# A change to a kernel

A Trainium2 kernel in Tile for eight cores. Each change is traced through the code before it is run; then its result is given, and at the end why.

## The kernel

This version passes the check below. Lines that stand in the diff are not repeated here, as marked.

~~~python
import numpy as np
import concourse.bass as bass
import concourse.tile as tile
from concourse import mybir
F32 = mybir.dt.float32
BF16 = mybir.dt.bfloat16
AF = mybir.ActivationFunctionType
OP = mybir.AluOpType
AX = mybir.AxisListType
H = 16
Q = 56
KV = 1500
NB = 2
ROWS = ("core_a", "core_b", "hbm")
GROUP = [list(range(8))]
def input_shard_spec():
    return {
        "x": (ROWS, None, None),
        "ctx_1024": (ROWS, None, None),
    }
def kernel(tc: tile.TileContext, ins: dict, outs: list) -> None:
    nc = tc.nc
    ins = {k: v[tuple(slice(None) for _ in v.shape)] for k, v in ins.items()}
    out = outs[0][:, :, :]
    pe, act, dve, pool = nc.tensor, nc.scalar, nc.vector, nc.gpsimd
    ident_d = nc.inline_tensor(np.eye(128, dtype=np.float32))
    with (
# ... lines 28 to 35 stand in the diff
            return W.tile(shape, dt, name=name)
        ctxn = wt("ctxn", [128, NB, 12, 130])
        wk = wt("wk", [128, H * 128])
        wv = wt("wv", [128, H * 128])
        wq = wt("wq", [128, 2, H * 128])
# ... lines 41 to 96 stand in the diff
            pool.affine_select(
                out=mask[64 * b : 64 * b + 64, :],
                in_=mask[64 * b : 64 * b + 64, :],
                pattern=[[-1, Q]],
                compare_op=OP.is_ge,
                fill=-3.0e38,
                base=0,
                channel_multiplier=1,
            )
        epsk = wt("epsk", [128, 1], F32)
        dve.memset(epsk[:], 128.0 * 1e-5)
        eps1 = wt("eps1", [128, 1], F32)
        dve.memset(eps1[:], 1e-5)
        g2 = wt("g2", [128, 1], F32)
        dve.tensor_mul(g2[:], gg[:, 0:1], gg[:, 1:2])
        bf = wt("bf", [128, 3, 2], F32)
# ... lines 113 to 135 stand in the diff
                    )
        qT = wt("qT", [128, 2, 128])
        kT = wt("kT", [128, 2, 128])
        for m in range(2):
            dve.tensor_scalar(qT[:, m, :], qk_ps[:, m, :], bf[:, 0, m : m + 1], 0.25, op0=OP.add, op1=OP.mult)
            dve.tensor_scalar(kT[:, m, :], qk_ps[:, 2 + m, :], bf[:, 1, m : m + 1], None, op0=OP.add)
        kbd = wt("kbd", [128, 2, NB, 8, Q])
        for m in range(2):
            for b in range(NB):
                pool.tensor_mul(
                    kbd[:, m, b],
                    kT[:, m, 64 * b : 64 * b + Q].unsqueeze(1).to_broadcast([128, 8, Q]),
                    bd8[:].unsqueeze(2).to_broadcast([128, 8, Q]),
# ... lines 149 to 161 stand in the diff
                v_ps[:].rearrange("p (g r d) -> p g r d", g=8, r=2),
                bd2[:].unsqueeze(1).unsqueeze(3).to_broadcast([112, 8, 2, 16]),
            )
# ... lines 165 to 171 stand in the diff
                    lhsT=qT[:, m, 64 * b : 64 * b + 64],
                    rhs=kbd[:, m, b],
                    start=True,
                    stop=True,
                )
            dve.tensor_add(
                s_sb[:, 8 * m : 8 * m + 8, :],
                s_ps[:],
                mask[:].unsqueeze(1).to_broadcast([128, 8, Q]),
# ... lines 181 to 199 stand in the diff
                    y_ps[64 * b : 64 * b + 64, 32 * g : 32 * g + 32],
                    lhsT=pT[:, g, 64 * b : 64 * b + 64],
                    rhs=vbd[b][:, g],
                    start=True,
                    stop=True,
                )
        y = wt("y", [128, H, 16])
# ... lines 207 to 219 stand in the diff
        def layernorm(r, dst, p0, n):
            st = S.tile([128, 6], F32, name="st", tag="st")
            mv = S.tile([128, 2], F32, name="mv", tag="mv")
            rstd = S.tile([128, 1], F32, name="rstd", tag="rstd")
            sl = slice(p0, p0 + n)
            dve.bn_stats(st[sl], r)
            dve.bn_aggr(mv[sl], st[sl])
            lt = S.tile([128, 1], F32, name="lt", tag="lt")
            act.activation(lt[sl], mv[sl, 1:2], AF.Ln, bias=eps1[sl])
            act.activation(rstd[sl], lt[sl], AF.Exp, scale=-0.5)
            dve.tensor_scalar(dst, r, mv[sl, 0:1], rstd[sl], op0=OP.subtract, op1=OP.mult)
        r1 = wt("r1", [128, 256], F32)
        dve.tensor_add(r1[:], o_ps[:], x_in[:])
        x1 = wt("x1", [128, 256], F32)
# ... lines 234 to 240 stand in the diff
        for c in range(2):
            dve.tensor_copy(
                x1T[:, c], x1t_ps[:, c, :].rearrange("p (b q) -> p b q", b=NB)[:, :, 0:Q]
# ... lines 244 to 257 stand in the diff
                    pe.matmul(
                        q_ps[:, i, :],
                        lhsT=wq[:, c, 128 * h : 128 * h + 128],
                        rhs=x1T[:, c],
                        start=(c == 0),
                        stop=(c == 1),
# ... lines 264 to 270 stand in the diff
            qh = S.tile([128, 4, NB * Q], BF16, name="qh", tag="qh")
            dve.scalar_tensor_tensor(
                qh[:].rearrange("p a b -> p (a b)"),
                q_ps[:].rearrange("p a b -> p (a b)"),
                g2[:],
                rq[:],
# ... lines 277 to 283 stand in the diff
                dve.tensor_copy(qp[:, b, 4 * g : 4 * g + 4, :], qp_ps[:, :, b, :])
# ... lines 285 to 460 stand in the diff
            cc.remote_dma_broadcast_einops(every[:], final[:], remote_sem=recv, repeat="R p f -> S p R f")
            cc.wait_inc(recv, 16, acquire=[every[:]])
        o4 = out.rearrange("(r b) i e -> b i r e", b=NB)
        for b in range(NB):
            nc.sync.dma_start(o4[b], every[64 * b : 64 * b + Q])
~~~

## The check

Each version is built for the chip and then run in the instruction-level simulator with its race detector on. The run must end, and the outputs must be finite and agree with the reference within bounds. A version can fail by a data race, a semaphore race, a deadlock, NaN or inf, wrong values, a read of memory that it has not written, or a refusal by the build. The simulator fills memory that was never written with NaN and refuses most reads of bytes that still belong to an earlier tile. Tile gives a tile its slot at its first write; tiles of one tag take their slots in the order in which the code first writes them, while other ready work may be reordered; a deadlock over slots is found when the kernel is built.

## Change 1, to the kernel above

~~~diff
--- before.py
+++ after.py
@@ -28,8 +28,8 @@
         nc.allow_low_precision(reason="0/1 tables"),
         tc.sbuf_pool(name="w", bufs=1) as W,
         tc.sbuf_pool(name="work", bufs=2) as S,
-        tc.psum_pool(name="kp", bufs=2) as KP,
-        tc.psum_pool(name="av", bufs=3) as AV,
+        tc.psum_pool(name="kp", bufs=5) as KP,
+        tc.psum_pool(name="av", bufs=2) as AV,
         tc.psum_pool(name="ss", bufs=1) as SSP,
     ):
         def wt(name, shape, dt=BF16):
@@ -41,56 +41,66 @@
         wo = wt("wo", [128, H, 256])
         p1n = wt("p1n", [128, 8, 256])
         p2n = wt("p2n", [128, 2, 1024])
-        sq_w = wt("sq_w", [128, 2, H, 16])
-        sk_w = wt("sk_w", [128, 2, H, 16])
-        sv_w = wt("sv_w", [128, 2, H, 16])
+        sq_w = wt("sq_w", [128, H, 2, 16])
+        sk_w = wt("sk_w", [128, H, 2, 16])
+        sv_w = wt("sv_w", [128, H, 2, 16])
         so_w = wt("so_w", [128, 2, 256])
         x_in = wt("x_in", [128, 256])
         bqkv = wt("bqkv", [128, 3, 2])
         gg = wt("gg", [128, 2])
         rows = wt("rows", [1, 256 + 1024 + 256])
-        ctx = ins["ctx_1024"]
+        act.preload_act_table_set("natural_log_exp_and_others")
         dve.memset(x_in[:], 0.0)
-        for b in range(NB):
-            nc.sync.dma_start(ctxn[0:125, b, :, 0:128], ctx[b].rearrange("(p t) c -> p t c", t=12))
-            if b == 0:
-                nc.sync.dma_start(wk[:], ins["L0_xattn_Wk"])
-        for b in range(NB):
-            nc.scalar.dma_start(x_in[64 * b : 64 * b + Q, :], ins["x"][b])
-        for w_, nm in ((sq_w, "L0_attn_Wq"), (sk_w, "L0_attn_Wk"), (sv_w, "L0_attn_Wv")):
-            for c in range(2):
-                nc.gpsimd.dma_start(
-                    w_[:, c], ins[nm][:, 128 * c : 128 * c + 128, :].rearrange("h p d -> p h d")
-                )
+        cx = [ins["ctx_1024"][b].rearrange("(p t) c -> p t c", t=12) for b in range(NB)]
+        def ld_ctx(eng, b, k):
+            eng.dma_start(ctxn[0:125, b, 4 * k : 4 * k + 4, 0:128], cx[b][:, 4 * k : 4 * k + 4, :])
+        def ld_row(eng, nm, a, n):
+            eng.dma_start(rows[:, a : a + n], ins[nm].rearrange("(o e) -> o e", o=1))
+        sp = nc.sync
+        ld_ctx(sp, 0, 0)
+        sp.dma_start(wk[:, 0:1024], ins["L0_xattn_Wk"][:, 0:1024])
+        for b in range(NB):
+            act.dma_start(x_in[64 * b : 64 * b + Q, :], ins["x"][b])
+        for w_, nm, eng in (
+            (sq_w, "L0_attn_Wq", act),
+            (sk_w, "L0_attn_Wk", pool),
+            (sv_w, "L0_attn_Wv", pool),
+        ):
+            eng.dma_start(w_[:], ins[nm].rearrange("h (p j) d -> p h j d", j=2))
+        ld_ctx(sp, 0, 1)
+        sp.dma_start(wk[:, 1024:2048], ins["L0_xattn_Wk"][:, 1024:2048])
         for i, nm in enumerate(("L0_attn_bq", "L0_attn_bk", "L0_attn_bv")):
-            nc.gpsimd.dma_start(
+            pool.dma_start(
                 bqkv[:, i, :], ins[nm].rearrange("h d -> (h d)").rearrange("(c p) -> p c", p=128)
             )
-        nc.sync.dma_start(so_w[:], ins["L0_attn_Wo"].rearrange("(c p) e -> p c e", p=128))
-        nc.gpsimd.dma_start(rows[:, 0:256], ins["L0_attn_bo"].rearrange("(o e) -> o e", o=1))
-        nc.gpsimd.dma_start(rows[:, 256:1280], ins["L0_ffn_proj1_bias"].rearrange("(o e) -> o e", o=1))
-        nc.gpsimd.dma_start(rows[:, 1280:1536], ins["L0_ffn_proj2_bias"].rearrange("(o e) -> o e", o=1))
-        nc.gpsimd.dma_start(gg[:, 0:1], ins["L0_xattn_gq"].rearrange("(p o) -> p o", o=1))
-        nc.gpsimd.dma_start(gg[:, 1:2], ins["L0_xattn_gk"].rearrange("(p o) -> p o", o=1))
-        nc.sync.dma_start(wq[:], ins["L0_xattn_Wq"].rearrange("(c p) n -> p c n", p=128))
-        nc.sync.dma_start(wv[:], ins["L0_xattn_Wv"])
-        nc.sync.dma_start(wo[:], ins["L0_xattn_Wo"].rearrange("(h p) e -> p h e", p=128))
-        nc.sync.dma_start(p1n[:], ins["L0_ffn_proj1"].rearrange("(j p) e -> p j e", p=128))
-        nc.sync.dma_start(p2n[:], ins["L0_ffn_proj2"].rearrange("(c p) n -> p c n", p=128))
-        ident_f = wt("ident_f", [128, 128], F32)
+        ld_ctx(sp, 0, 2)
+        sp.dma_start(so_w[:], ins["L0_attn_Wo"].rearrange("(c p) e -> p c e", p=128))
+        sp.dma_start(wq[:], ins["L0_xattn_Wq"].rearrange("(c p) n -> p c n", p=128))
+        ld_row(pool, "L0_attn_bo", 0, 256)
+        pool.dma_start(gg[:, 0:1], ins["L0_xattn_gq"].rearrange("(p o) -> p o", o=1))
+        pool.dma_start(gg[:, 1:2], ins["L0_xattn_gk"].rearrange("(p o) -> p o", o=1))
+        for k in range(3):
+            ld_ctx(sp, 1, k)
+        ld_row(pool, "L0_ffn_proj1_bias", 256, 1024)
+        ld_row(pool, "L0_ffn_proj2_bias", 1280, 256)
+        sp.dma_start(p1n[:], ins["L0_ffn_proj1"].rearrange("(j p) e -> p j e", p=128))
+        sp.dma_start(p2n[:], ins["L0_ffn_proj2"].rearrange("(c p) n -> p c n", p=128))
+        sp.dma_start(wv[:], ins["L0_xattn_Wv"])
+        sp.dma_start(wo[:], ins["L0_xattn_Wo"].rearrange("(h p) e -> p h e", p=128))
+        def band(t, n, width):
+            pool.memset(t, 1.0)
+            for base, cm, st in ((0, 1, -width), (width - 1, -1, width)):
+                pool.affine_select(
+                    out=t, in_=t, pattern=[[st, n]], compare_op=OP.is_ge, fill=0.0, base=base, channel_multiplier=cm
+                )
         ident = wt("ident", [128, 128])
-        nc.sync.dma_start(ident_f[:], ident_d[:, :])
-        dve.tensor_copy(ident[:], ident_f[:])
+        band(ident[:], 128, 1)
         ones = wt("ones", [128, 128])
         dve.memset(ones[:], 1.0)
         bd8 = wt("bd8", [128, 8])
-        dve.tensor_reduce(
-            bd8[:], ident_f[:].rearrange("p (h d) -> p h d", d=16), axis=AX.X, op=OP.add
-        )
+        band(bd8[:], 8, 16)
         bd2 = wt("bd2", [112, 2])
-        dve.tensor_reduce(
-            bd2[:], ident_f[0:112, 0:112].rearrange("p (h d) -> p h d", d=56), axis=AX.X, op=OP.add
-        )
+        band(bd2[:], 2, 56)
         mask = wt("mask", [128, Q], F32)
         pool.memset(mask[:], 0.0)
         for b in range(NB):
@@ -113,23 +123,27 @@
         dve.tensor_copy(bf[:], bqkv[:])
         for b in range(NB):
             pool.memset(ctxn[0:125, b, :, 128:129], 1.0)
+        x2b = wt("x2b", [128, 256])
+        pool.memset(x2b[:], 0.0)
+        x2 = wt("x2", [128, 256], F32)
+        pool.memset(x2[:], 0.0)
         def rsqrt(dst, src, bias, scale=1.0, pre=None):
             tmp = S.tile([dst.shape[0], int(np.prod(dst.shape[1:]))], F32, name="ln_tmp", tag="ln_tmp")
             t = tmp[:]
             act.activation(t, src, AF.Ln, bias=bias, scale=scale)
             act.activation(dst, t, AF.Exp, scale=-0.5)
         xT = wt("xT", [128, 2, 128])
-        tp = AV.tile([128, 2, 128], BF16, name="tp", tag="av")
+        tp = KP.tile([128, 2, 128], BF16, name="tp", tag="kp")
         for c in range(2):
-            pe.transpose(tp[:, c, :], x_in[:, 128 * c : 128 * c + 128], ident[:])
+            pe.transpose(tp[:, c, :], x_in[:].rearrange("t (p j) -> t j p", j=2)[:, c, :], ident[:])
         dve.tensor_copy(xT[:], tp[:])
-        qk_ps = AV.tile([128, 4, 128], F32, name="qk_ps", tag="av")
+        qk_ps = KP.tile([128, 4, 128], F32, name="qk_ps", tag="kp")
         for i, w_ in enumerate((sq_w, sk_w)):
             for m in range(2):
                 for c in range(2):
                     pe.matmul(
                         qk_ps[:, 2 * i + m, :],
-                        lhsT=w_[:, c, 8 * m : 8 * m + 8, :],
+                        lhsT=w_[:, 8 * m : 8 * m + 8, c, :],
                         rhs=xT[:, c, :],
                         start=(c == 0),
                         stop=(c == 1),
@@ -149,13 +163,13 @@
                 )
         vbd = []
         for b in range(NB):
-            v_ps = AV.tile([112, 256], F32, name="v_ps", tag="av")
+            v_ps = KP.tile([112, 256], F32, name="v_ps", tag="kp")
             for c in range(2):
                 xd = S.tile([128, 2, Q], BF16, name="xd", tag="xd", bufs=4)
                 pool.tensor_copy(
                     xd[:], xT[:, c, 64 * b : 64 * b + Q].unsqueeze(1).to_broadcast([128, 2, Q])
                 )
-                pe.matmul(v_ps[:], lhsT=xd[:], rhs=sv_w[:, c], start=(c == 0), stop=(c == 1))
+                pe.matmul(v_ps[:], lhsT=xd[:], rhs=sv_w[:, :, c, :], start=(c == 0), stop=(c == 1))
             vb = wt(f"vbd{b}", [112, 8, 2, 16])
             dve.tensor_mul(
                 vb[:],
@@ -165,7 +179,7 @@
             vbd.append(vb)
         s_sb = wt("s_sb", [128, H, Q], F32)
         for m in range(2):
-            s_ps = AV.tile([128, 8, Q], F32, name="s_ps", tag="av")
+            s_ps = KP.tile([128, 8, Q], F32, name="s_ps", tag="kp")
             for b in range(NB):
                 pe.matmul(
                     s_ps[64 * b : 64 * b + 64],
@@ -181,19 +195,19 @@
             )
         mx = wt("mx", [128, H], F32)
         dve.tensor_reduce(mx[:], s_sb[:], axis=AX.X, op=OP.max)
-        dve.tensor_sub(s_sb[:], s_sb[:], mx[:].unsqueeze(2).to_broadcast([128, H, Q]))
+        pool.tensor_sub(s_sb[:], s_sb[:], mx[:].unsqueeze(2).to_broadcast([128, H, Q]))
         prob = wt("prob", [128, H, Q])
         act.activation(prob[:], s_sb[:], AF.Exp)
         sm = wt("sm", [128, H], F32)
         dve.tensor_reduce(sm[:], prob[:], axis=AX.X, op=OP.add)
         rs = wt("rs", [128, H], F32)
         dve.reciprocal(rs[:], sm[:])
-        pt_ps = AV.tile([112, 8, 128], BF16, name="pt_ps", tag="av")
+        pt_ps = KP.tile([112, 8, 128], BF16, name="pt_ps", tag="kp")
         for g in range(8):
             pe.transpose(pt_ps[:, g, :], prob[:, 2 * g : 2 * g + 2, :], ident[:])
         pT = wt("pTs", [112, 8, 128])
         act.copy(pT[:], pt_ps[:])
-        y_ps = AV.tile([128, 256], F32, name="y_ps", tag="av")
+        y_ps = KP.tile([128, 256], F32, name="y_ps", tag="kp")
         for b in range(NB):
             for g in range(8):
                 pe.matmul(
@@ -207,13 +221,13 @@
         dve.tensor_mul(
             y[:], y_ps[:].rearrange("p (h d) -> p h d", h=H), rs[:].unsqueeze(2).to_broadcast([128, H, 16])
         )
-        yt_ps = AV.tile([128, 2, 128], BF16, name="yt_ps", tag="av")
+        yt_ps = KP.tile([128, 2, 128], BF16, name="yt_ps", tag="kp")
         yT = wt("yT", [128, 2, 128])
         for m in range(2):
             pe.transpose(yt_ps[:, m, :], y[:, 8 * m : 8 * m + 8, :], ident[:])
         for m in range(2):
             dve.tensor_scalar(yT[:, m, :], yt_ps[:, m, :], bf[:, 2, m : m + 1], None, op0=OP.add)
-        o_ps = AV.tile([128, 256], F32, name="o_ps", tag="av")
+        o_ps = KP.tile([128, 256], F32, name="o_ps", tag="kp")
         for m in range(2):
             pe.matmul(o_ps[:], lhsT=yT[:, m, :], rhs=so_w[:, m, :], start=(m == 0), stop=False)
         pe.matmul(o_ps[:], lhsT=ones[0:1, :], rhs=rows[:, 0:256], start=False, stop=True)
@@ -234,7 +248,7 @@
         layernorm(r1[:], x1[:], 0, 128)
         x1b = wt("x1b", [128, 256])
         pool.tensor_copy(x1b[:], x1[:])
-        x1t_ps = AV.tile([128, 2, 128], BF16, name="x1t_ps", tag="av")
+        x1t_ps = KP.tile([128, 2, 128], BF16, name="x1t_ps", tag="kp")
         for c in range(2):
             pe.transpose(x1t_ps[:, c, :], x1b[:, 128 * c : 128 * c + 128], ident[:])
         x1T = wt("x1T", [128, 2, NB, Q])
@@ -244,14 +258,14 @@
             )
         wkT = wt("wkT", [128, H, 128])
         for g in range(2):
-            t_ps = AV.tile([128, 8, 128], BF16, name="t_ps", tag="av")
+            t_ps = KP.tile([128, 8, 128], BF16, name="t_ps", tag="kp")
             for i in range(8):
                 h = 8 * g + i
                 pe.transpose(t_ps[:, i, :], wk[:, 128 * h : 128 * h + 128], ident[:])
             dve.tensor_copy(wkT[:, 8 * g : 8 * g + 8, :], t_ps[:])
         qp = wt("qp", [128, NB, H, Q])
         for g in range(4):
-            q_ps = AV.tile([128, 4, NB * Q], F32, name="q_ps", tag="av")
+            q_ps = KP.tile([128, 4, NB * Q], F32, name="q_ps", tag="kp")
             for i in range(4):
                 h = 4 * g + i
                 for c in range(2):
@@ -264,7 +278,7 @@
                     )
             qs = S.tile([128, 4 * NB * Q], BF16, name="qs", tag="qs")
             act.activation(qs[:], q_ps[:].rearrange("p a b -> p (a b)"), AF.Square)
-            m_ps = AV.tile([128, 4 * NB * Q], F32, name="m_ps", tag="av")
+            m_ps = KP.tile([128, 4 * NB * Q], F32, name="m_ps", tag="kp")
             pe.matmul(m_ps[:], lhsT=ones[:], rhs=qs[:], start=True, stop=True)
             rq = S.tile([128, 4 * NB * Q], F32, name="rq", tag="rq")
             rsqrt(rq[:], m_ps[:], eps1[:], scale=1.0 / 128)
@@ -277,7 +291,7 @@
                 op0=OP.mult,
                 op1=OP.mult,
             )
-            qp_ps = AV.tile([128, 4, NB, Q], F32, name="qp_ps", tag="av")
+            qp_ps = KP.tile([128, 4, NB, Q], F32, name="qp_ps", tag="kp")
             for i in range(4):
                 pe.matmul(qp_ps[:, i], lhsT=wkT[:, 4 * g + i, :], rhs=qh[:, i, :], start=True, stop=True)
             for b in range(NB):
@@ -285,176 +299,225 @@
         ctxT = wt("ctxT", [128, NB, KV + 4])
         for b in range(NB):
             pool.memset(ctxT[:, b, KV : KV + 4], 0.0)
-            for g in range(2):
-                c_ps = KP.tile([128, 6, 128], BF16, name="c_ps", tag="kp")
-                for i in range(6):
-                    pe.transpose(c_ps[:, i, 0:125], ctxn[0:125, b, 6 * g + i, 0:128], ident[0:125, 0:125])
-                dst = ctxT[:, b, 750 * g : 750 * g + 750].rearrange("p (t k) -> p t k", t=6)
-                if g == 0:
-                    dve.tensor_copy(dst, c_ps[:, :, 0:125])
-                else:
-                    act.copy(dst, c_ps[:, :, 0:125])
-        def ffn_weights():
-            p1T = wt("p1T", [128, 2, 1024])
-            p2T = wt("p2T", [128, 8, 256])
-            for c in range(2):
-                t_ps = AV.tile([128, 8, 128], BF16, name="t_ps", tag="av")
-                for j in range(8):
-                    pe.transpose(t_ps[:, j, :], p1n[:, j, 128 * c : 128 * c + 128], ident[:])
-                dve.tensor_copy(p1T[:, c, :], t_ps[:].rearrange("p a b -> p (a b)"))
-                t_ps = AV.tile([128, 8, 128], BF16, name="t_ps", tag="av")
-                for j in range(8):
-                    pe.transpose(t_ps[:, j, :], p2n[:, c, 128 * j : 128 * j + 128], ident[:])
-                dve.tensor_copy(p2T[:, :, 128 * c : 128 * c + 128], t_ps[:])
-            return p1T, p2T
-        p1T, p2T = ffn_weights()
+        def ctx_transpose(b, k):
+            c_ps = KP.tile([128, 4, 128], BF16, name="c_ps", tag="kp")
+            for i in range(4):
+                pe.transpose(c_ps[:, i, 0:125], ctxn[0:125, b, 4 * k + i, 0:128], ident[0:125, 0:125])
+            dst = ctxT[:, b, 500 * k : 500 * k + 500].rearrange("p (t k) -> p t k", t=4)
+            if k == 1:
+                act.copy(dst, c_ps[:, :, 0:125])
+            else:
+                dve.tensor_copy(dst, c_ps[:, :, 0:125])
+        p1T = wt("p1T", [128, 2, 1024])
+        p2T = wt("p2T", [128, 8, 256])
+        def ffn_weights(c):
+            t_ps = KP.tile([128, 8, 128], BF16, name="t_ps", tag="kp")
+            for j in range(8):
+                pe.transpose(t_ps[:, j, :], p1n[:, j, 128 * c : 128 * c + 128], ident[:])
+            act.copy(p1T[:, c, :], t_ps[:].rearrange("p a b -> p (a b)"))
+            t_ps = KP.tile([128, 8, 128], BF16, name="t_ps", tag="kp")
+            for j in range(8):
+                pe.transpose(t_ps[:, j, :], p2n[:, c, 128 * j : 128 * j + 128], ident[:])
+            dve.tensor_copy(p2T[:, :, 128 * c : 128 * c + 128], t_ps[:])
         ss_ps = SSP.tile([128, 6, 4, H], F32, name="ss_ps")
         rk = wt("rk", [128, 6, 4, H], F32)
         final = wt("final", [128, 256])
+        LAG = 6
         def norms(blk):
             b, o = blk // 3, 500 * (blk % 3)
-            for hp in range(8):
-                k_ps = KP.tile([128, 2, 512], F32, name="k_ps", tag="kp")
-                for i in range(2):
-                    h = 2 * hp + i
+            sqs = {}
+            def reduce(h):
+                for t in range(4):
                     pe.matmul(
-                        k_ps[:, i, 0:503],
-                        lhsT=wk[:, 128 * h : 128 * h + 128],
-                        rhs=ctxT[:, b, o : o + 503],
+                        ss_ps[:, blk, t, h : h + 1],
+                        lhsT=sqs[h][:, 125 * t : 125 * t + 128],
+                        rhs=ones[:, 0:1],
                         start=True,
                         stop=True,
                     )
-                sq = S.tile([128, 2, 504], BF16, name="sq", tag="sq", bufs=4)
-                if hp % 8 in (2, 5, 7):
-                    kc = S.tile([128, 2, 504], BF16, name="kc", tag="kc", bufs=3)
-                    dve.tensor_copy(kc[:, :, 0:503], k_ps[:, :, 0:503])
-                    pool.tensor_mul(sq[:, :, 0:503], kc[:, :, 0:503], kc[:, :, 0:503])
+            for h in range(H):
+                k_ps = KP.tile([128, 512], F32, name="k_ps", tag="kp")
+                pe.matmul(
+                    k_ps[:, 0:503],
+                    lhsT=wk[:, 128 * h : 128 * h + 128],
+                    rhs=ctxT[:, b, o : o + 503],
+                    start=True,
+                    stop=True,
+                )
+                sq = S.tile([128, 504], BF16, name="sq", tag="sq", bufs=10)
+                if h % 5 in (1, 3):
+                    kc = S.tile([128, 504], BF16, name="kc", tag="kc", bufs=4)
+                    dve.tensor_copy(kc[:, 0:503], k_ps[:, 0:503])
+                    pool.tensor_mul(sq[:, 0:503], kc[:, 0:503], kc[:, 0:503])
                 else:
-                    act.activation(sq[:, :, 0:503], k_ps[:, :, 0:503], AF.Square)
-                for i in range(2):
-                    for t in range(4):
-                        pe.matmul(
-                            ss_ps[:, blk, t, 2 * hp + i : 2 * hp + i + 1],
-                            lhsT=sq[:, i, 125 * t : 125 * t + 128],
-                            rhs=ones[:, 0:1],
-                            start=True,
-                            stop=True,
-                        )
+                    act.activation(sq[:, 0:503], k_ps[:, 0:503], AF.Square)
+                sqs[h] = sq
+                if h >= LAG:
+                    reduce(h - LAG)
+                yield
+            for h in range(H - LAG, H):
+                reduce(h)
             rsqrt(
                 rk[:, blk].rearrange("p a b -> p (a b)"),
                 ss_ps[:, blk].rearrange("p a b -> p (a b)"),
                 epsk[:],
             )
+            yield
         def attend(blk, av):
             b, o = blk // 3, 500 * (blk % 3)
+            def weighted(tt, pr):
+                for i in range(7):
+                    w_ = pr[0:125, 128 * i : 128 * i + 128]
+                    if i < 6:
+                        parts = [(av[i // 3], 129 * (i % 3), 0, 129)]
+                    else:
+                        parts = [(av[0], 387, 0, 125), (av[1], 387, 125, 129)]
+                    for a_, at, lo, hi in parts:
+                        pe.matmul(
+                            a_[:, at : at + hi - lo],
+                            lhsT=w_,
+                            rhs=ctxn[0:125, b, tt, lo:hi],
+                            start=(tt == 0 and i % 3 == 0 and i < 6),
+                            stop=(tt == 11),
+                            skip_group_check=True,
+                        )
+            last = None
             for t in range(4):
                 tt = 4 * (blk % 3) + t
-                s_ps = KP.tile([128, H, 64], F32, name="st_ps", tag="kp")
+                sc = S.tile([128, H, Q], F32, name="sc", tag="sc", bufs=3)
                 for g in range(2):
+                    s_ps = KP.tile([128, 8, Q], F32, name="st_ps", tag="kp")
                     pe.matmul(
-                        s_ps[:, 8 * g : 8 * g + 8, 0:Q],
+                        s_ps[:],
                         lhsT=ctxT[:, b, o + 125 * t : o + 125 * t + 128],
                         rhs=qp[:, b, 8 * g : 8 * g + 8, :],
                         start=True,
                         stop=True,
                     )
-                sc = S.tile([128, H, Q], F32, name="sc", tag="sc", bufs=3)
-                dve.tensor_mul(
-                    sc[:], s_ps[:, :, 0:Q], rk[:, blk, t, :].unsqueeze(2).to_broadcast([128, H, Q])
-                )
-                pr = S.tile([128, H * Q], BF16, name="pr", tag="pr", bufs=3)
+                    dve.tensor_mul(
+                        sc[:, 8 * g : 8 * g + 8],
+                        s_ps[:],
+                        rk[:, blk, t, 8 * g : 8 * g + 8].unsqueeze(2).to_broadcast([128, 8, Q]),
+                    )
+                pr = S.tile([128, H * Q], BF16, name="pr", tag="pr", bufs=4)
                 act.activation(pr[:], sc[:].rearrange("p a b -> p (a b)"), AF.Exp)
-                for i in range(7):
-                    pe.matmul(
-                        av[i // 3][:, 129 * (i % 3) : 129 * (i % 3) + 129],
-                        lhsT=pr[0:125, 128 * i : 128 * i + 128],
-                        rhs=ctxn[0:125, b, tt, 0:129],
-                        start=(tt == 0 and i % 3 == 0),
-                        stop=(tt == 11),
-                        skip_group_check=True,
-                    )
-        def tail(b, av):
+                if last is not None:
+                    weighted(*last)
+                last = (tt, pr)
+                yield
+            weighted(*last)
+            yield
+        def values(b, av):
             p0 = 64 * b
             rows_ = slice(p0, p0 + Q)
+            an = S.tile([128, 7, 128], BF16, name="an", tag="an")
+            rd = S.tile([128, 7], F32, name="rd", tag="rd", bufs=2)
+            v = [a_[:, 0:387].rearrange("p (n c) -> p n c", c=129) for a_ in av]
+            for k in range(2):
+                dve.reciprocal(rd[:, 3 * k : 3 * k + 3], v[k][:, :, 128])
+            dve.reciprocal(rd[:, 6:7], av[1][:, 390:391])
+            for k in range(2):
+                dve.tensor_mul(
+                    an[:, 3 * k : 3 * k + 3, :],
+                    v[k][:, :, 0:128],
+                    rd[:, 3 * k : 3 * k + 3].unsqueeze(2).to_broadcast([128, 3, 128]),
+                )
+            act.activation(an[:, 6, 0:125], av[0][:, 387:512], AF.Copy, scale=rd[:, 6:7])
+            act.activation(an[:, 6, 125:128], av[1][:, 387:390], AF.Copy, scale=rd[:, 6:7])
             at_ps = KP.tile([128, 7, 128], BF16, name="at_ps", tag="kp")
-            an = S.tile([128, 7, 128], BF16, name="an", tag="an")
-            for k in range(3):
-                n = 3 if k < 2 else 1
-                v = av[k][:, 0 : 129 * n].rearrange("p (n c) -> p n c", c=129)
-                rd = S.tile([128, 3], F32, name="rd", tag="rd", bufs=3)
-                dve.reciprocal(rd[:, 0:n], v[:, :, 128])
-                dve.tensor_mul(
-                    an[:, 3 * k : 3 * k + n, :],
-                    v[:, :, 0:128],
-                    rd[:, 0:n].unsqueeze(2).to_broadcast([128, n, 128]),
-                )
             for i in range(7):
                 pe.transpose(at_ps[:, i, :], an[:, i, :], ident[:])
             aT = S.tile([128, H * Q], BF16, name="aT", tag="aT")
-            act.copy(aT[:], at_ps[:].rearrange("p a b -> p (a b)"))
-            ot_ps = KP.tile([128, H, 64], F32, name="ot_ps", tag="kp")
-            for h in range(H):
-                pe.matmul(
-                    ot_ps[:, h, 0:Q],
-                    lhsT=wv[:, 128 * h : 128 * h + 128],
-                    rhs=aT[:, Q * h : Q * h + Q],
-                    start=True,
-                    stop=True,
-                )
+            af = at_ps[:].rearrange("p a b -> p (a b)")
+            act.copy(aT[:, 0:448], af[:, 0:448])
+            dve.tensor_copy(aT[:, 448:896], af[:, 448:896])
             oT = S.tile([128, H, Q], BF16, name="oT", tag="oT")
-            dve.tensor_copy(oT[:, 0:8], ot_ps[:, 0:8, 0:Q])
-            act.copy(oT[:, 8:16], ot_ps[:, 8:16, 0:Q])
-            xo_ps = AV.tile([128, 256], F32, name="xo_ps", tag="av")
+            for g in range(2):
+                ot_ps = KP.tile([128, 8, Q], F32, name="ot_ps", tag="kp")
+                for i in range(8):
+                    h = 8 * g + i
+                    pe.matmul(
+                        ot_ps[:, i, :],
+                        lhsT=wv[:, 128 * h : 128 * h + 128],
+                        rhs=aT[:, Q * h : Q * h + Q],
+                        start=True,
+                        stop=True,
+                    )
+                if g == 0:
+                    dve.tensor_copy(oT[:, 0:8], ot_ps[:])
+                else:
+                    act.copy(oT[:, 8:16], ot_ps[:])
+            xo_ps = KP.tile([128, 256], F32, name="xo_ps", tag="kp")
             for h in range(H):
                 pe.matmul(xo_ps[rows_], lhsT=oT[:, h, :], rhs=wo[:, h, :], start=(h == 0), stop=(h == 15))
             r2 = S.tile([128, 256], F32, name="r2", tag="r2")
             dve.tensor_add(r2[rows_], xo_ps[rows_], x1[rows_])
-            x2 = S.tile([128, 256], F32, name="x2", tag="x2")
             layernorm(r2[rows_], x2[rows_], p0, Q)
-            x2b = S.tile([128, 256], BF16, name="x2b", tag="x2b")
             dve.tensor_copy(x2b[rows_], x2[rows_])
-            xt_ps = AV.tile([128, 2, 64], BF16, name="xt_ps", tag="av")
+        def ffn():
+            xt_ps = KP.tile([128, 2, 128], BF16, name="xt_ps", tag="kp")
             for c in range(2):
-                pe.transpose(
-                    xt_ps[:, c, 0:Q], x2b[rows_, 128 * c : 128 * c + 128], ident[rows_, p0 : p0 + Q]
-                )
-            x2T = S.tile([128, 2, Q], BF16, name="x2T", tag="x2T")
-            dve.tensor_copy(x2T[:], xt_ps[:, :, 0:Q])
-            h_ps = KP.tile([128, 8, 64], F32, name="h_ps", tag="kp")
+                pe.transpose(xt_ps[:, c, :], x2b[:, 128 * c : 128 * c + 128], ident[:])
+            x2T = wt("x2T", [128, 2, 128])
+            dve.tensor_copy(x2T[:], xt_ps[:])
+            hT = wt("hT", [128, 8, 128])
+            for g in range(2):
+                h_ps = KP.tile([128, 4, 128], F32, name="h_ps", tag="kp")
+                for i in range(4):
+                    j = 4 * g + i
+                    pe.matmul(
+                        h_ps[:, i, :],
+                        lhsT=rows[:, 256 + 128 * j : 256 + 128 * j + 128],
+                        rhs=ones[0:1, :],
+                        start=True,
+                        stop=False,
+                    )
+                    for c in range(2):
+                        pe.matmul(
+                            h_ps[:, i, :],
+                            lhsT=p1T[:, c, 128 * j : 128 * j + 128],
+                            rhs=x2T[:, c, :],
+                            start=False,
+                            stop=(c == 1),
+                        )
+                act.activation(hT[:, 4 * g : 4 * g + 4, :], h_ps[:], AF.Gelu)
+            f_ps = KP.tile([128, 256], F32, name="f_ps", tag="kp")
+            pe.matmul(f_ps[:], lhsT=ones[0:1, :], rhs=rows[:, 1280:1536], start=True, stop=False)
             for j in range(8):
-                for c in range(2):
-                    pe.matmul(
-                        h_ps[:, j, 0:Q],
-                        lhsT=p1T[:, c, 128 * j : 128 * j + 128],
-                        rhs=x2T[:, c, :],
-                        start=(c == 0),
-                        stop=False,
-                    )
-                pe.matmul(
-                    h_ps[:, j, 0:Q],
-                    lhsT=rows[:, 256 + 128 * j : 256 + 128 * j + 128],
-                    rhs=ones[0:1, 0:Q],
-                    start=False,
-                    stop=True,
-                )
-            hT = S.tile([128, 8, Q], BF16, name="hT", tag="hT")
-            act.activation(hT[:], h_ps[:, :, 0:Q], AF.Gelu)
-            f_ps = AV.tile([128, 256], F32, name="f_ps", tag="av")
-            for j in range(8):
-                pe.matmul(f_ps[rows_], lhsT=hT[:, j, :], rhs=p2T[:, j, :], start=(j == 0), stop=False)
-            pe.matmul(f_ps[rows_], lhsT=ones[0:1, 0:Q], rhs=rows[:, 1280:1536], start=False, stop=True)
+                pe.matmul(f_ps[:], lhsT=hT[:, j, :], rhs=p2T[:, j, :], start=False, stop=(j == 7))
             r3 = S.tile([128, 256], F32, name="r3", tag="r3")
-            dve.tensor_add(r3[rows_], f_ps[rows_], x2[rows_])
-            layernorm(r3[rows_], final[rows_], p0, Q)
-        pool.memset(final[:], 0.0)
-        for b in range(NB):
-            av = None
-            for k in range(3):
-                norms(3 * b + k)
-            av = [AV.tile([128, 512], F32, name=f"av{k}", tag="av") for k in range(3)]
-            for k in range(3):
-                attend(3 * b + k, av)
-            tail(b, av)
+            dve.tensor_add(r3[:], f_ps[:], x2[:])
+            layernorm(r3[:], final[:], 0, 128)
+        def run(*gens):
+            for g in gens:
+                for _ in g:
+                    pass
+        def weave(slow, fast):
+            fast = iter(fast)
+            for _ in slow:
+                for _ in range(3):
+                    next(fast, None)
+            for _ in fast:
+                pass
+        for k in range(3):
+            ctx_transpose(0, k)
+            run(norms(k))
+        ctx_transpose(1, 0)
+        run(norms(3))
+        for c in range(2):
+            ffn_weights(c)
+        ctx_transpose(1, 1)
+        ctx_transpose(1, 2)
+        av = [AV.tile([128, 512], F32, name=f"av{k}", tag="av") for k in range(2)]
+        weave(attend(0, av), norms(4))
+        weave(attend(1, av), norms(5))
+        run(attend(2, av))
+        av2 = [AV.tile([128, 512], F32, name=f"av{k}", tag="av") for k in range(2)]
+        values(0, av)
+        for k in range(3):
+            run(attend(3 + k, av2))
+        values(1, av2)
+        ffn()
         every = wt("every", [128, 8, 256])
         with tc.collective(replica_groups=GROUP, shared_outs=[every[:]], sems=1) as cc:
             (recv,) = cc.sems
~~~

### Trace

1. Hunks in order.
- Pools: `KP` goes from 2 to 5 slots, `AV` from 3 to 2, `SSP` stays at 1.
- Loads: `sq_w/sk_w/sv_w` become `[128, H, 2, 16]`; ctx comes in three parts per batch, `wk` in two; queues change. `ident`, `bd8` and `bd2` are built by `band` on Pool.
- `x2b` and `x2` become persistent, zeroed tiles. `xT` takes channels `2p+j`.
- The attention, `qs`, `t_ps` and `qp_ps` PSUM tiles move from tag `av` to `kp`.
- `tensor_sub` on `s_sb` moves to Pool.
- `ctxT` filling becomes `ctx_transpose(b, k)`, 500 columns a call; `ffn_weights(c)` is split.
- `norms` becomes a generator over single heads with `LAG = 6`, `sq` at 10 slots, `kc` at 4.
- `attend` becomes a generator; the seventh block is split over `av[0]` and `av[1]`.
- `tail` splits into `values` and one `ffn`; the driver interleaves everything anew.

2. PSUM space. `k_ps` is 512·4 = 2048 bytes, `qk_ps` 4·128·4 = 2048, `t_ps` 8·128·2 = 2048, `q_ps` 4·112·4 = 1792, `h_ps` 2048, `st_ps` 8·56·4 = 1792, `ss_ps` 6·4·16·4 = 1536. Each fits one 2 KiB bank. 5 + 2 + 1 = 8 banks, the exact number per partition.

3. Are the weight layout and `xT` consistent? Source `"h (p j) d -> p h j d"` puts channel 2p+j at `[p, h, j]`. `x_in[:].rearrange("t (p j) -> t j p", j=2)[:, c, :]` puts channel 2p+c on partition p of `xT[:, c]`. The uses `w_[:, 8 * m : 8 * m + 8, c, :]` and `sv_w[:, :, c, :]` pick the same c, with column order (h, d) as before. The contraction over p and c covers all 256 channels.

4. Does `band` give the old tables? The first select keeps p − width·h ≥ 0, the second width − 1 − p + width·h ≥ 0. For width 16, h = 3 this is p = 48..63; for width 1 it is the identity; for width 56, h = 1, p = 56..111. These are the former tables, written on SBUF, so Pool is legal. The DMA casts cannot be settled in full, since input dtypes are not printed; `so_w` was already loaded from SP, so only `sq_w` on ACT is a new exposure.

5. Accumulation in `av`. At tt = 0, `start` is set for i = 0 on `av[0]` and i = 3 on `av[1]`. The Trainium skill's PSUM page says that such a matmul clears the bits of its whole bank over the written quadrants, and that a later one without the flag overwrites where the bit is clear. i = 1, 2 use columns 129..386 and i = 6 uses 387..511 of `av[0]`; i = 4, 5 and then i = 6 at 387..390 use `av[1]`. The columns are disjoint, and no second start falls in the bank. At tt = 5 and tt = 11 all flags are off and all bits set, so they add. Column 390 is ctx column 128, the ones, which `dve.reciprocal(rd[:, 6:7], av[1][:, 390:391])` reads.

6. Slots. At h = 0 one `sq` is live; at h = 9, `sq` 3..9 are live until `reduce(3)`, seven of ten; at h = 15, 9..15, after which the closing loop drains 10..15. `pr` keeps two of four live. `av2` is first written in `attend(3, av2)`, after `values(0, av)` has read `av` in code. Each `kp` tile is evacuated by code that needs no later `kp` tile. No slot cycle appears.

7. What does `norms` read of `ctxT`, and who wrote it? The read is `rhs=ctxT[:, b, o : o + 503]` with `o = 500 * (blk % 3)`. The writers are `pool.memset(ctxT[:, b, KV : KV + 4], 0.0)`, columns 1500..1503, and `dst = ctxT[:, b, 500 * k : 500 * k + 500]`. The driver runs `ctx_transpose(0, k)` and then `run(norms(k))`.
- k = 0: written for b = 0 are 0..499 and 1500..1503. `norms(0)` reads 0..502. Columns 500, 501 and 502 have no writer yet.
- k = 1: written are 0..999. `norms(1)` reads 500..1002; 1000..1002 have no writer yet.
- k = 2: `norms(2)` reads 1000..1502, all written thanks to the memset.
- `ctx_transpose(1, 0)` then `run(norms(3))`: columns 500..502 of b = 1 are unwritten, because `ctx_transpose(1, 1)` comes after.
- `norms(4)` and `norms(5)` come after all three parts of b = 1.

Before the change the whole of `ctxT` was filled in a loop ahead of any `norms`.

8. Could scheduling let the later write land first? The read comes earlier in program order than `ctx_transpose(0, 1)`, so the tracked dependence is write-after-read: the copy into 500..999 must wait for the matmuls of `norms(0)`. So on every schedule the sixteen matmuls of block 0 read three unwritten columns. `ctxT` sits in `W` with its own name, and no other printed line writes it.

9. Does the value matter? The NaN in columns 500..502 goes through `k_ps[:, 0:503]` to `sq[:, 0:503]`. In `reduce`, t = 3 uses 375..502 as `lhsT`, so the three columns become partitions 125..127 of `ss_ps`, then of `rk`, `sc` and `pr`. `weighted` takes `pr[0:125, ...]`, so the NaN would not reach the output. The read itself is still one of never-written bytes, which the check counts as a failure, and it precedes any NaN result.

10. Remaining places. `sc` halves are both written before the Exp. In `ffn`, `x2b` and `x2` are zeroed over all 128 partitions, so the full-height transpose and `f_ps[:]` read written rows. `h_ps` groups start on the bias matmul and end at c = 1, one after another. `layernorm(r3[:], final[:], 0, 128)` fills all of `final`. `aT` is written as 0..447 and 448..895. A `Copy` activation with a per-partition scale is consistent with the scalar page's pointer operands.

11. Weighing. The layout, banks, flags and slots hold. The overlap of three columns between neighbouring 500-column blocks is not covered when `norms` runs right after its own block's transpose. It occurs on every schedule, first in the first matmul of `norms(0)`. The NaN it yields is only a consequence, held to rows 125..127. The forecast is a failure by reading memory never written.

Verdict before the run: it reads memory that it has not written, or goes out of bounds (chance of passing: 5 in 100).

### Result

The version was refused by the build.

~~~text
AssertionError: matmul: the stationary operand (lhsT) lowers to [[512, 128], [32, 8], [1, 16]], which must be a [K, M] pattern with exactly one free dimension (got 3 dims including the partition dim); slice or rearrange lhsT so its free dims merge (the compiler back end: "RHS AP can only have one free dimension")
~~~

## Trying a fix

The message refuses a stationary operand of three dims, [[512, 128], [32, 8], [1, 16]]. The change laid `sq_w` and `sk_w` out as `[128, H, 2, 16]`, so a partition row has 512 elements, and `w_[:, 8 * m : 8 * m + 8, c, :]` takes 8 heads at step 32 with 16 elements each. 32 is not 16, so (h, d) cannot merge. A repair can supply the 128 columns per c as one free dimension. A reordered SBUF copy before the matmuls keeps the changed loads; loading by c would shorten their runs. `sv_w` is a moving operand, and other printed stationary slices merge. Behind the refusal lies step 7's fault, where `norms` reads columns 500..502 and 1000..1002 unwritten. Zeroing all of `ctxT` mends that without delaying the blocks.

~~~diff
--- before.py
+++ after.py
@@ -140,9 +140,11 @@
         qk_ps = KP.tile([128, 4, 128], F32, name="qk_ps", tag="kp")
         for i, w_ in enumerate((sq_w, sk_w)):
+            wc = S.tile([128, 2, H, 16], BF16, name="wc", tag="wc")
+            dve.tensor_copy(wc[:], w_[:].rearrange("p h j d -> p j h d"))
             for m in range(2):
                 for c in range(2):
                     pe.matmul(
                         qk_ps[:, 2 * i + m, :],
-                        lhsT=w_[:, 8 * m : 8 * m + 8, c, :],
+                        lhsT=wc[:, c, 8 * m : 8 * m + 8, :],
                         rhs=xT[:, c, :],
                         start=(c == 0),
@@ -299,5 +301,5 @@
         ctxT = wt("ctxT", [128, NB, KV + 4])
         for b in range(NB):
-            pool.memset(ctxT[:, b, KV : KV + 4], 0.0)
+            pool.memset(ctxT[:, b, :], 0.0)
         def ctx_transpose(b, k):
             c_ps = KP.tile([128, 4, 128], BF16, name="c_ps", tag="kp")
~~~

In `wc` the head step is 16, so eight heads merge into 128 columns, in the old order. Two slots add 2 KiB per partition. The zeroed columns make every early read defined; they reach only rows 125..127, which `pr[0:125, ...]` drops, and later transposes overwrite them before `attend`. What remains is the build's view of the strided moving operand `sv_w[:, :, c, :]` and of later lines that the refusal left untried, such as the scaled `Copy`. Those weigh less than the two cures. Chance of passing: 77 in 100.

The patched version produced NaN or inf.

~~~text
concourse.bass_interp.WorkerFailure: Worker process crashed during simulation: 1 (exit code 1), 2 (exit code 1), 3 (exit code 1), 4 (exit code 1), 5 (exit code 1), 6 (exit code 1), 7 (exit code 1), 8 (exit code 1)
Worker 1 raised bass_rust.NonfiniteError: dt.float32@sc_1198_set:[[896, 128], [1, 896]]_acted has 1031 nonfinite elements, 0.8989606584821428%
(The other workers' errors are in this exception's `raised`, and on stderr.)
~~~

### A second try, on top of the first

The refusal is gone; the first patch fell short on the second fault. The message names `sc`, which is fed to an activation, and counts 1031 of 128·896 values as nonfinite. Block 0's `norms` now sees zeros in columns 500..502, so `ss_ps` is 0 in rows 125..127 at t = 3 and `rk` becomes 1/sqrt(128e-5), about 28. `attend(0, av)` later multiplies that by scores from the real columns, which `ctx_transpose(0, 1)` has put there. Products above 88 overflow in Exp; three such rows hold 2688 values, so 1031 fits. Blocks 1 and 3 have the same mismatch. A repair can keep these rows out of Exp. Only `pr[0:125, ...]` is used, so limiting the activation suffices; moving transposes ahead would delay the early blocks.

~~~diff
--- before.py
+++ after.py
@@ -403,5 +403,5 @@
                     )
                 pr = S.tile([128, H * Q], BF16, name="pr", tag="pr", bufs=4)
-                act.activation(pr[:], sc[:].rearrange("p a b -> p (a b)"), AF.Exp)
+                act.activation(pr[0:125], sc[0:125].rearrange("p a b -> p (a b)"), AF.Exp)
                 if last is not None:
                     weighted(*last)
~~~

The Exp now covers exactly the 125 rows whose norms and scores come from the same columns, where normalised scores stay small. Rows 125..127 of `pr` are left unwritten and `weighted` slices them off, so no read meets them. `sc` itself stays finite in those rows. The count of 1031 fits the padding rows; a hidden overflow in real rows, or a fault later in `values` and `ffn`, which the crash left untried, is the remaining risk. Chance of passing: 82 in 100.

The patched version passed the check.

The run confirms the hunks together. The run before it had the `memset` hunk without the Exp hunk and gave nonfinite values; no run had the Exp hunk without the `memset` hunk, and the patched version was not run on a chip. These two hunks deal with values that `pr[0:125, ...]` keeps from the output anyway: they make the reads defined and the Exp finite, as the check demands, and do not change what the output is computed from. The build fault is cured. Two DVE copies are added, and `ctx_transpose(0, 1)` still waits for block 0's matmuls. The first try's "without delaying the blocks" is not quite right: the copies of `ctx_transpose` now also wait for the Pool fill of the columns that they write. "exactly the 125 rows whose norms and scores come from the same columns" is false: only t = 3 of blocks 0, 1 and 3 has the mismatch, and elsewhere all 128 rows agree.

## Why change 1 failed

The rule that decides the first fault comes from the message: a stationary operand must be a [K, M] pattern with exactly one free dimension. Before the change the layout `[128, 2, H, 16]` met it, because in `w_[:, c, 8 * m : 8 * m + 8, :]` the head step equals the run.

The second run showed a fault that the first patch brought in by filling columns early with zeros. Its rule is arithmetic: a normalised score is bounded only where the norm and the score come from the same column. A norm taken from zeros leaves `epsk` alone to set `rk`, and an fp32 Exp of a large score is infinite. Before the change, the whole of `ctxT` was filled ahead of any `norms`, so both sides of each product saw one column.

On a chip. The build refuses this version, so no program exists and nothing reaches a chip.

The trace in hindsight. Step 3 went wrong. It checked only channels and "column order (h, d) as before", assuming that any slice with the right elements is a legal `lhsT`. Step 11's "The layout, banks, flags and slots hold" repeats the error as to the layout.

Three smaller statements were also false, without bearing on the result. Step 1 counts `qs` among the PSUM tiles that move to tag `kp`; `qs` is an `S` tile, and the tiles that move there are `q_ps` and `m_ps`. Step 6 says that each `kp` tile is evacuated by code that needs no later `kp` tile; `q_ps` is read together with `rq`, which comes from the later `m_ps`. The two need only two of the five slots, so this makes no slot cycle. Step 5 says that at tt = 11 all flags are off; `stop=(tt == 11)` is on there, but only the start flag clears bits, so the matmuls still add.

The columns counted in steps 7 to 9 recount correctly, but no run reached that read in its unwritten state: the build stopped first, so ranking it first in step 11 was wrong. Step 9 rightly held the bad values to rows 125..127. The first try relied on the slice `pr[0:125, ...]` and overlooked that the Exp before it took all 128 rows. The patched version writes all of `ctxT` before `norms` and keeps those rows out of the Exp.

To carry over. When a change reorders the dims of a tile that a matmul takes as `lhsT`, write out the slice's steps and counts and check that the free dims merge into one, besides checking that the right elements are picked. When padding is given a value, follow it through each instruction up to the slice that drops it.
